# A change to a kernel

A Trainium2 kernel in raw Bass. Each change is traced through the code before it is run; then its result is given, and at the end why.

## The inputs

The reference program's inputs, by name, type and shape:

~~~text
x: float32 [64, 32, 512]
itok_B_0_7: int32 [64]
itok_B_2182_4065: int32 [64]
_lenS: int32 [64]
L0_cond_W_sess: float32 [8, 32, 64]
L0_cond_b_sess: float32 [8, 64]
L0_cond_W2: float32 [64, 32]
L0_cond_b2: float32 [32]
L0_ffn_A: float32 [4, 16, 512]
L0_ffn_B: float32 [4, 512, 16]
L0_ffn_Wr: float32 [4, 512]
L1_cond_W: float32 [512, 512]
L1_cond_Wr: float32 [8, 512]
L1_cond_A: float32 [8, 16, 512]
L1_cond_B: float32 [8, 512, 16]
L1_ffn_W_base: float32 [512, 512]
L1_ffn_b_base: float32 [512]
L1_ffn_enc0: float32 [32, 512]
L1_ffn_enc1: float32 [8, 512]
L1_ffn_coefs0: float32 [3, 512, 32]
L1_ffn_coefs1: float32 [3, 512, 8]
L1_ffn_mask0: bool [3, 512, 32]
L1_ffn_mask1: bool [3, 512, 8]
~~~

## The kernel

This version passes the check below. Parts that the changes do not touch are left out, as marked.

~~~python
from contextlib import ExitStack
import numpy as np
import concourse.bass as bass
from concourse import mybir
class Tile:
    def __init__(self, n, c, ring, total):
        self.n, self.c, self.ring, self.total = n, c, ring, total
        self.slot = c % ring
    def __add__(self, d):
        return Tile(self.n, self.c + d, self.ring, self.total)
    def __sub__(self, d):
        return self + (-d)
# ... lines 13 to 15 left out
    def count(self, per_tile=1, more=0):
        if self.n is None:
            return per_tile * self.c + more
        return self.n * (per_tile * self.ring) + (per_tile * self.c + more)
    def round(self, per_round, more=0):
        if self.n is None:
            return per_round * (self.c // self.ring) + more
        return self.n * per_round + (per_round * (self.c // self.ring) + more)
    def after(self, d):
        return self.n is not None or self.c >= d
def run_tiles(eng, ring, total, first, last, body):
    head = 2 * ring - 1
    rounds = (total - 2 - head) // ring
    stop = head + rounds * ring
    for c in range(first, head):
        body(Tile(None, c, ring, total))
    with eng.Fori(0, rounds) as n:
        for c in range(head, head + ring):
            body(Tile(n, c, ring, total))
    for c in range(stop, last + 1):
        body(Tile(None, c, ring, total))
def adaln_ffn(nc, x, session_ids, seq_lens, channel_counts, W_sess, b_sess, W2, b2, A0, B0, Wr0,
              W, Wr1, A1, B1, W_base, b_base, enc0, enc1, coefs0, coefs1, mask0, mask1, dft, out):
    fp32, f32r = mybir.dt.float32, mybir.dt.float32r
    i32, u8 = mybir.dt.int32, mybir.dt.uint8
    ALU = mybir.AluOpType
    ACT = mybir.ActivationFunctionType
    X = mybir.AxisListType.X
    ds = bass.ds
    NB, C, T = x.shape
    S, _, H = W_sess.shape
    P = 128
    QB = P // C
    NT = NB // QB
    NC = T // P
    E0, R = A0.shape[0], A0.shape[1]
    E1 = A1.shape[0]
    D = T
    K0, K1 = E0 * R, E1 * R
    NM = K0 + E0
    R0, R1 = enc0.shape[0], enc1.shape[0]
    RE = R0 + R1
    NE = coefs0.shape[0]
    L1C = K1 + E1
    NX = L1C + D
    HX = NX // 2
    OA = HX - L1C
    LANG_BIAS, SCALE0, SCALE1, NEG = 5.0, 4.0, 2.0, -3.0e38
# ... lines 64 to 66 left out
    with ctx:
        def sb(name, shape, dt=fp32):
            return ctx.enter_context(nc.sbuf_tensor(name, shape, dt))
        def sem(name):
            return ctx.enter_context(nc.semaphore(name))
        bank = [ctx.enter_context(nc.psum_tensor(f"bank{k}", [P, 512], fp32)) for k in range(8)]
        ident = sb("ident", [P, P])
        delta = sb("delta", [P, C])
# ... lines 75 to 81 left out
        rev1 = sb("rev1", [P, E1])
        lane1 = sb("lane1", [P, E1])
        id_b = sb("id_b", [P, NB], i32)
        cc_b = sb("cc_b", [P, NB], i32)
        sl_b = sb("sl_b", [P, NB], i32)
        id_tok = sb("id_tok", [P, NT])
# ... lines 88 to 100 stand in the diff
        routers = sb("routers", [NM + E1, D])
        routersT = sb("routersT", [P, NC, NM + E1])
        w_nat = sb("w_nat", [P, NC, D])
# ... lines 104 to 117 stand in the diff
        mxh = sb("mxh", [P, NC, NX], f32r)
        mxl = sb("mxl", [P, NC, NX], f32r)
        bmh = sb("bmh", [P, NX], f32r)
        bml = sb("bml", [P, NX], f32r)
# ... lines 122 to 124 left out
        xn = sb("xn", [P, 2, T])
        xh = [sb(f"xh{k}", [P, T], f32r) for k in range(2)]
        xl = [sb(f"xl{k}", [P, T], f32r) for k in range(2)]
        wbh = [sb(f"wbh{k}", [P, QB, H], f32r) for k in range(2)]
        wbl = [sb(f"wbl{k}", [P, QB, H], f32r) for k in range(2)]
        hact = sb("hact", [P, 2, 2, T])
        ysum = sb("ysum", [P, 2, NC, QB, C])
        y0 = sb("y0", [P, 2, NC, QB, C])
        mid = sb("mid", [P, NT, NM])
        r0 = [sb(f"r0_{k}", [P, NT, E0]) for k in range(7)]
        s0 = [sb(f"s0_{k}", [P, NT]) for k in range(8)]
        gates0 = sb("gates0", [P, NT, E0])
# ... lines 137 to 140 left out
        gm = sb("gm", [P, 3, 2, K0])
        gmt = [sb(f"gmt{k}", [P, P], f32r) for k in range(3)]
# ... lines 143 to 145 left out
        r1 = [sb(f"r1_{k}", [P, E1]) for k in range(8)]
        s1 = [sb(f"s1_{k}", [P, 1]) for k in range(9)]
        o_sb = sb("o_sb", [P, 3, D])
        lens_in, sess_in, bsess_in, w2_in, b2_in = map(sem, ("lens_in", "sess_in", "bsess_in", "w2_in", "b2_in"))
        routers_in, coef_in, dft_in, enc_in = map(sem, ("routers_in", "coef_in", "dft_in", "enc_in"))
# ... lines 151 to 158 stand in the diff
        xh_ready, xl_ready, wb_ready = sem("xh_ready"), sem("xl_ready"), sem("wb_ready")
        a_done, h_ready = sem("a_done"), sem("h_ready")
        y_done, ysum_ready, y0_ready = sem("y_done"), sem("ysum_ready"), sem("y0_ready")
        mid_done, mid_saved = sem("mid_done"), sem("mid_saved")
        g_done, g_saved, wb_done, wb_saved = sem("g_done"), sem("g_saved"), sem("wb_done"), sem("wb_saved")
        a1t_done, a1t_saved, m1_done, m1_saved = sem("a1t_done"), sem("a1t_saved"), sem("m1_done"), sem("m1_saved")
        mx_ready, mxh_ready, mxl_ready, wr1_saved = sem("mx_ready"), sem("mxh_ready"), sem("mxl_ready"), sem("wr1_saved")
        m2_done, m2h_ready, m2l_ready = sem("m2_done"), sem("m2h_ready"), sem("m2l_ready")
        bm_done, bmh_ready, bml_ready = sem("bm_done"), sem("bmh_ready"), sem("bml_ready")
        route0, gap0_ready, exp0_ready, gates0_ready = sem("route0"), sem("gap0_ready"), sem("exp0_ready"), sem("gates0_ready")
        x2_in = [sem(f"x2_in{k}") for k in range(3)]
        xt_done, xth_ready, xtl_ready = sem("xt_done"), sem("xth_ready"), sem("xtl_ready")
        gm_ready, gmt_done, gmth_ready, gmtl_ready = sem("gm_ready"), sem("gmt_done"), sem("gmth_ready"), sem("gmtl_ready")
        l1_done, route1, gap1_ready, exp1_ready = sem("l1_done"), sem("route1"), sem("gap1_ready"), sem("exp1_ready")
        gh_ready, ght_done, ghth_ready, ghtl_ready = sem("gh_ready"), sem("ght_done"), sem("ghth_ready"), sem("ghtl_ready")
        out_done, out_saved, half_saved, gate1 = sem("out_done"), sem("out_saved"), sem("half_saved"), sem("gate1")
        stored = [sem(f"stored{k}") for k in range(3)]
# ... lines 176 to 181 stand in the diff
            sp.dma_start(id_b[:, :], session_ids.partition_broadcast(P)).then_inc(lens_in, 16)
            sp.dma_start(cc_b[:, :], channel_counts.partition_broadcast(P)).then_inc(lens_in, 16)
            sp.dma_start(sl_b[:, :], seq_lens.partition_broadcast(P)).then_inc(lens_in, 16)
            sp.dma_start(w_sess[:, :, :], W_sess.rearrange("(j s) c h -> (s c) j h", j=2)).then_inc(sess_in, 16)
            sp.dma_start(routers[0:K0, :], A0.rearrange("e r t -> (e r) t")).then_inc(routers_in, 16)
            sp.dma_start(routers[K0:NM, :], Wr0).then_inc(routers_in, 16)
            sp.dma_start(routers[NM:NM + E1, :], Wr1).then_inc(routers_in, 16)
            def load(t):
                if not t.real:
                    return
                if t.after(2):
                    sp.wait_ge(xl_ready, t.count(1, -1))
# ... lines 194 to 206 left out
            def step(t):
                load2(t + 2)
                store(t - 2)
# ... lines 210 to 213 left out
        def _(pool):
# ... lines 215 to 233 left out
            g.affine_select(out=quad[:, :], in_=quad[:, :], compare_op=ALU.is_ge, fill=0.0,
                            base=0, pattern=[[-C, QB]], channel_multiplier=1).then_inc(zeroed, 1)
            pool.wait_ge(zeroed, 4 + QB)
            g.affine_select(out=quad[:, :], in_=quad[:, :], compare_op=ALU.is_ge, fill=0.0,
                            base=C - 1, pattern=[[C, QB]], channel_multiplier=-1).then_inc(zeroed, 1)
            g.affine_select(out=ident[:, :], in_=ident[:, :], compare_op=ALU.not_equal, fill=1.0,
                            base=0, pattern=[[-1, P]], channel_multiplier=1).then_inc(ident_ready, 1)
            g.memset(w2_blk[:, :], 0.0).then_inc(zeroed, 1)
            g.memset(enc[:, :], 0.0).then_inc(zeroed, 1)
            g.memset(wsum[:, :, :], 0.0).then_inc(zeroed, 1)
            pool.wait_ge(zeroed, 8 + QB)
            pool.dma_start(w2_blk[0:H, 0:C], W2).then_inc(w2_in, 16)
# ... lines 246 to 270 stand in the diff
                pool.wait_ge(ysum_ready, t.count(1, 1))
                if t.after(2):
                    pool.wait_ge(mid_done, t.count(1, -1))
                g.tensor_tensor(y0[:, t.slot, :, :, :], ysum[:, t.slot, :, :, :],
# ... lines 275 to 316 stand in the diff
                    act.wait_ge(a_done, t.count(2, j + 1))
                    if t.after(2) and j == 0:
# ... lines 319 to 347 stand in the diff
                    if u.after(3):
# ... lines 349 to 364 stand in the diff
            v = nc.vector
            dve.wait_ge(consts, 5)
            v.tensor_scalar(quad_tmp[:, 0:1], p_col[:, :], float(C), None, ALU.is_ge).then_inc(prep, 1)
            dve.wait_ge(prep, 1)
            for q in range(2, QB):
                src, dst = (quad_tmp[:, q % 2:q % 2 + 1], quad_tmp[:, (q + 1) % 2:(q + 1) % 2 + 1])
                if q == QB - 1:
                    dst = quad_no[:, :]
                v.scalar_tensor_tensor(dst, p_col[:, :], float(C * q), src, ALU.is_ge, ALU.add).then_inc(prep, 1)
                dve.wait_ge(prep, q)
            v.scalar_tensor_tensor(in_quad[:, :], quad_no[:, :], -float(C), p_col[:, :], ALU.mult, ALU.add).then_inc(prep, 1)
            dve.wait_ge(lens_in, 48)
            for j in range(2):
                v.tensor_scalar(id_eq[:, j, :], id_b[:, :], -float(j * S // 2), quad_no[:, :], ALU.add,
                                ALU.is_equal).then_inc(prep, 1)
# ... lines 380 to 421 stand in the diff
                if u.real:
                    dve.wait_ge(xh_ready, u.count(1, 1))
                    v.tensor_tensor(xl[u.slot][:, :], xn[:, u.slot, :], xh[u.slot][:, :].bitcast(fp32),
                                    ALU.subtract).then_inc(xl_ready, 1)
                u = t - 1
                if u.real:
                    dve.wait_ge(y_done, u.count(1, 1))
                    if u.after(2):
                        dve.wait_ge(y0_ready, u.count(1, -1))
                    v.tensor_tensor(ysum[:, u.slot, :, :, :].rearrange("p k b c -> p (k b) c"),
                                    bank_y[u.slot][:, :].rearrange("p (n c) -> p n c", c=C),
                                    b2_b[:, :].unsqueeze(1).to_broadcast([P, NC * QB, C]), ALU.add).then_inc(ysum_ready, 1)
                u = t - 2
                if u.real:
                    dve.wait_ge(mid_done, u.count(1, 1))
                    v.tensor_copy(mid[:, ds(u.count(), 1), :].squeeze(1), bank_mid[:, 0:NM]).then_inc(mid_saved, 1)
            run_tiles(dve, 2, NT, -1, NT + 1, step)
            done = [0]
            def then(ins, s):
                done[0] += 1
                ins.then_inc(s, 1)
                dve.wait_ge(s, done[0])
# ... lines 444 to 447 left out
            def over(s):
                return s[:, :].unsqueeze(2).to_broadcast(wide)
            def first_max(values, top, eq, ranked, best, hot):
                then(v.tensor_reduce(top[:, :], values, X, ALU.max), route0)
                then(v.tensor_tensor(eq[:, :, :], values, over(top), ALU.is_equal), route0)
                then(v.tensor_tensor(ranked[:, :, :], eq[:, :, :], rev, ALU.mult), route0)
                then(v.tensor_reduce(best[:, :], ranked[:, :, :], X, ALU.max), route0)
                then(v.tensor_tensor(hot[:, :, :], ranked[:, :, :], over(best), ALU.is_equal), route0)
            first_max(logits, s0[0], r0[0], r0[1], s0[1], r0[2])
# ... lines 457 to 467 stand in the diff
            dve.wait_ge(a1t_saved, 1)
            dve.wait_ge(wr1_saved, 1)
            for d in range(NC):
                dve.wait_ge(m1_saved, d + 1)
                diag = mx[:, d, L1C + d * P:L1C + (d + 1) * P]
                v.tensor_tensor(diag, diag, ident[:, :], ALU.add).then_inc(mx_ready, 1)
            for d in range(NC):
                dve.wait_ge(mxh_ready, d + 1)
                v.tensor_tensor(mxl[:, d, :], mx[:, d, :], mxh[:, d, :].bitcast(fp32), ALU.subtract).then_inc(mxl_ready, 1)
            dve.wait_ge(m2h_ready, 1)
# ... lines 478 to 488 stand in the diff
                n = [0]
                def then1(ins):
# ... lines 491 to 497 stand in the diff
                then1(v.scalar_tensor_tensor(w, l, top, rev1[:, :], ALU.is_equal, ALU.mult))
                then1(v.tensor_reduce(best, w, X, ALU.max))
                then1(v.tensor_scalar(hot1, w, best, None, ALU.is_equal))
# ... lines 501 to 524 stand in the diff
                                bank_1[:, 0:K1].rearrange("p (e r) -> p e r", e=E1),
                                gate.unsqueeze(2).to_broadcast([P, E1, R]), ALU.mult).then_inc(gh_ready, 1)
            def step2(t):
                u = t - 1
                if u.real:
                    route(u)
                u = t + 1
                if u.real:
# ... lines 533 to 545 stand in the diff
                    if u.after(3):
                        dve.wait_ge(stored[u.slot], u.round(16))
# ... lines 548 to 575 stand in the diff
            mm(bank[7][:, 0:NB], b_sess2[:, :, :].rearrange("s a h -> s (a h)"), one_hot[:, :],
               start=True, stop=True).then_inc(hbias_done, 1)
            pe.wait_ge(routers_in, 48)
            pe.wait_ge(ident_ready, 1)
            n = NM + E1
# ... lines 581 to 621 stand in the diff
                last = mm(bank[5][:, :], wsum[:, k, :], dft_sb[:, k, :], start=(k == 0), stop=(k == NC - 1))
            last.then_inc(g_done, 1)
            pe.wait_ge(wbase_in, 16)
            pe.wait_ge(enc_in, 32)
            pe.wait_ge(g_saved, 1)
            for m in range(NC):
                if m >= 2:
                    pe.wait_ge(wb_saved, m - 1)
                mm(bank[6 + m % 2][:, :], enc[:, m * P:(m + 1) * P], g_t[:, :], start=True, stop=False)
                for k in range(NC):
                    last = mm(bank[6 + m % 2][:, k * P:(k + 1) * P], wbase_nat[:, k, m * P:(m + 1) * P], ident[:, :],
                              start=False, stop=(k == NC - 1))
                last.then_inc(wb_done, 1)
            pe.wait_ge(a1_in, 16)
# ... lines 636 to 641 stand in the diff
                for m in range(NC):
                    last = mm(bank[d][:, :], w_nat[:, m, d * P:(d + 1) * P], wb_t[:, m, :], start=(m == 0), stop=(m == NC - 1))
                last.then_inc(m1_done, 1)
            pe.wait_ge(b_scaled, 3)
            pe.wait_ge(mid_saved, NT)
            for m in range(NC):
                last = mm(bank[4][:, :], b1_scaled[:, m, :], wb_t[:, m, :], start=(m == 0), stop=(m == NC - 1))
            last.then_inc(m2_done, 1)
            pe.wait_ge(mx_ready, NC)
# ... lines 651 to 662 stand in the diff
                    pe.wait_ge(x2_in[u.slot], u.round(16, 16))
                    if u.after(1):
                        pe.wait_ge(xtl_ready, u.count())
# ... lines 666 to 671 stand in the diff
                    b_0, b_1 = slots[u.slot]
                    for lhs, rhs in ((ght_h, m2h), (ght_h, m2l), (ght_l, m2h)):
                        mm(b_0[:, L1C:HX], lhs[u.slot][:, :], rhs[:, 0:OA], start=False, stop=False, skip_group_check=True)
                        last = mm(b_1[:, 0:HX], lhs[u.slot][:, :], rhs[:, OA:D], start=False, stop=False, skip_group_check=True)
# ... lines 676 to 681 stand in the diff
                    for k in range(NC):
                        for part, (lhs, rhs) in enumerate(((xth, mxh), (xth, mxl), (xtl, mxh))):
                            for h in range(2):
                                mm(slots[u.slot][h][:, 0:HX], lhs[u.slot][:, k, :], rhs[:, k, h * HX:(h + 1) * HX],
                                   start=(k == 0 and part == 0), stop=False)
# ... lines 687 to 710 stand in the diff
        "L1_ffn_b_base", "L1_ffn_enc0", "L1_ffn_enc1", "L1_ffn_coefs0", "L1_ffn_coefs1", "L1_ffn_mask0", "L1_ffn_mask1"]
def half_irfft(n):
    t = np.arange(n)
# ... lines 714 to 734 left out
~~~

## The check

Each version is built for the chip and then run in the instruction-level simulator with its race detector on. The run must end, and the outputs must be finite and agree with the reference within bounds. A version can fail by a data race, a semaphore race, a deadlock, NaN or inf, wrong values, a read of memory that it has not written, or a refusal by the build. The simulator fills memory that was never written with NaN and refuses most reads of bytes that still belong to an earlier tile.

## Change 1, to the kernel above

~~~diff
--- before.py
+++ after.py
@@ -88,13 +88,12 @@
         t_mask = sb("t_mask", [P, NC, NB])
         id_eq = sb("id_eq", [P, 2, NB])
         id_sel = sb("id_sel", [P, 2, NB])
-        select = sb("select", [P, 2 * NB, C])
+        select = sb("select", [P, 2 * NB, C], f32r)
         one_hot = sb("one_hot", [S, NB])
         w_sess = sb("w_sess", [P, 2, H])
+        w_sess2 = sb("w_sess2", [P, 2, 2, H], f32r)
         b_sess2 = sb("b_sess2", [S, 2, H])
-        w_sel = sb("w_sel", [P, NT, H])
-        w_selh = sb("w_selh", [P, NT, H], f32r)
-        w_sell = sb("w_sell", [P, NT, H])
+        w_sel = sb("w_sel", [P, NT, 2, H])
         h_bias = sb("h_bias", [P, NB // 2])
         w2_blk = sb("w2_blk", [P, 2 * C])
         b2_b = sb("b2_b", [P, C])
@@ -104,14 +103,14 @@
         wbase_nat = sb("wbase_nat", [P, NC, D])
         dft_sb = sb("dft_sb", [P, NC, D])
         enc = sb("enc", [P, D])
-        coef = sb("coef", [P, NE, NC, RE])
-        mask = sb("mask", [P, NE, NC, RE], u8)
+        coef = sb("coef", [P, NE * NC, RE])
+        mask = sb("mask", [P, NE * NC, RE], u8)
         wsum = sb("wsum", [P, NC, P])
         g_t = sb("g_t", [P, D])
         wb_t = sb("wb_t", [P, NC, D])
         a1_nat = sb("a1_nat", [P, D])
-        b1_t = sb("b1_t", [P, NC, K1])
-        b0_t = sb("b0_t", [P, NC, K0])
+        b1_t = sb("b1_t", [P, E1 * NC, R])
+        b0_t = sb("b0_t", [P, E0 * NC, R])
         b0_dup = sb("b0_dup", [P, NC, 2, K0])
         b1_scaled = sb("b1_scaled", [P, NC, K1])
         mx = sb("mx", [P, NC, NX])
@@ -151,8 +150,9 @@
         wbase_in, w_in, a1_in, b1_in, b0_in, bias_in = map(sem, ("wbase_in", "w_in", "a1_in", "b1_in", "b0_in", "bias_in"))
         zeroed, consts, ident_ready = sem("zeroed"), sem("consts"), sem("ident_ready")
         prep, select_ready, bias_hot = sem("prep"), sem("select_ready"), sem("bias_hot")
+        id_sel_ready = sem("id_sel_ready")
         wsel_done, hbias_done, routers_done = sem("wsel_done"), sem("hbias_done"), sem("routers_done")
-        wsel_saved, wsel_split, hbias_saved = sem("wsel_saved"), sem("wsel_split"), sem("hbias_saved")
+        wsess_split, wsel_saved, hbias_saved = sem("wsess_split"), sem("wsel_saved"), sem("hbias_saved")
         routersT_saved, wsum_ready, b_scaled = sem("routersT_saved"), sem("wsum_ready"), sem("b_scaled")
         wsum_step = sem("wsum_step")
         x1_in = [sem(f"x1_in{k}") for k in range(2)]
@@ -176,6 +176,13 @@
         bank_a, bank_y, bank_mid = bank[0:2], bank[2:4], bank[4]
         slots = [(bank[0], bank[1]), (bank[2], bank[3]), (bank[4], bank[5])]
         bank_g, bank_x = bank[6], bank[7]
+        bank_bm = bank[5], bank[3]
+        def select_part(engine, k):
+            n = NB // 2
+            return engine.tensor_tensor(
+                select[:, k * n:(k + 1) * n, :],
+                id_sel[:, :, :].rearrange("p j b -> p (j b)")[:, k * n:(k + 1) * n].unsqueeze(2).to_broadcast([P, n, C]),
+                delta[:, :].unsqueeze(1).to_broadcast([P, n, C]), ALU.mult)
         block = ctx.enter_context(nc.Block())
         @block.sync
         def _(sp):
@@ -246,25 +253,25 @@
             pool.dma_start(w2_blk[H:2 * H, C:2 * C], W2).then_inc(w2_in, 16)
             pool.dma_start(enc[0:R0, :], enc0).then_inc(enc_in, 16)
             pool.dma_start(enc[R0:RE, :], enc1).then_inc(enc_in, 16)
-            pool.wait_ge(b0_in, 16 * NC)
+            pool.wait_ge(id_sel_ready, 2)
+            select_part(g, 2).then_inc(select_ready, 1)
+            select_part(g, 3).then_inc(select_ready, 1)
+            pool.wait_ge(b0_in, 16)
             for k in range(2):
-                g.tensor_scalar(b0_dup[:, :, k, :], b0_t[:, :, :], SCALE0, None, ALU.mult).then_inc(b_scaled, 1)
-            pool.wait_ge(b1_in, 16 * NC)
-            g.tensor_scalar(b1_scaled[:, :, :], b1_t[:, :, :], SCALE1, None, ALU.mult).then_inc(b_scaled, 1)
-            def split_x(t):
+                g.tensor_scalar(b0_dup[:, :, k, :].rearrange("p k (e r) -> p k e r", e=E0),
+                                b0_t[:, :, :].rearrange("p (e k) r -> p k e r", e=E0), SCALE0, None, ALU.mult).then_inc(b_scaled, 1)
+            def spread_w(t):
                 if not t.real:
                     return
                 if t.after(2):
                     pool.wait_ge(a_done, t.count(2, -2))
-                pool.wait_ge(x1_in[t.slot], t.round(16, 16))
                 if t.n is None and t.c == 0:
-                    pool.wait_ge(wsel_split, 4)
+                    pool.wait_ge(wsel_saved, 4)
                 shape = [P, QB, H]
                 on = quad[:, :].unsqueeze(2).to_broadcast(shape)
-                for dst, src in ((wbh[t.slot], w_selh[:, :, :].bitcast(fp32)), (wbl[t.slot], w_sell[:, :, :])):
-                    g.tensor_tensor(dst[:, :, :], src[:, ds(t.count(), 1), :].to_broadcast(shape), on,
+                for part, dst in enumerate((wbh, wbl)):
+                    g.tensor_tensor(dst[t.slot][:, :, :], w_sel[:, ds(t.count(), 1), part, :].to_broadcast(shape), on,
                                     ALU.mult).then_inc(wb_ready, 1)
-                g.tensor_copy(xh[t.slot][:, :], xn[:, t.slot, :]).then_inc(xh_ready, 1)
             def mask_y(t):
                 if not t.real:
                     return
@@ -275,42 +282,59 @@
                                 t_mask[:, :, ds(t.count(QB), QB)].unsqueeze(3).to_broadcast([P, NC, QB, C]),
                                 ALU.mult).then_inc(y0_ready, 1)
             def step(t):
-                split_x(t + 1)
+                spread_w(t + 1)
                 mask_y(t - 1)
             run_tiles(pool, 2, NT, -1, NT + 1, step)
-            for d in range(NC):
-                pool.wait_ge(mx_ready, d + 1)
-                g.tensor_copy(mxh[:, d, :], mx[:, d, :]).then_inc(mxh_ready, 1)
+            def gate_l0(t):
+                if not t.real:
+                    return
+                if t.after(3):
+                    pool.wait_ge(gmt_done, t.count(1, -2))
+                shape = [P, 2, E0, R]
+                g.tensor_tensor(gm[:, t.slot, :, :].rearrange("p a (e r) -> p a e r", e=E0),
+                                mid[:, ds(t.count(), 1), 0:K0].rearrange("p a (e r) -> p a e r", e=E0).to_broadcast(shape),
+                                gates0[:, ds(t.count(), 1), :].unsqueeze(3).to_broadcast(shape),
+                                ALU.mult).then_inc(gm_ready, 1)
+            pool.wait_ge(gates0_ready, 1)
+            run_tiles(pool, 3, NT, -2, NT + 1, lambda t: gate_l0(t + 2))
         @block.scalar
         def _(act):
             a = nc.scalar
             act.dma_start(b_sess2[:, 0, :], b_sess).then_inc(bsess_in, 16)
             act.dma_start(b_sess2[:, 1, :], b_sess).then_inc(bsess_in, 16)
             act.dma_start(b2_b[:, :], b2.partition_broadcast(P)).then_inc(b2_in, 16)
-            for e in range(NE):
-                act.dma_start(coef[:, e, :, 0:R0], coefs0[e].rearrange("(k p) r -> p k r", p=P)).then_inc(coef_in, 16)
-                act.dma_start(coef[:, e, :, R0:RE], coefs1[e].rearrange("(k p) r -> p k r", p=P)).then_inc(coef_in, 16)
-                act.dma_start(mask[:, e, :, 0:R0], mask0[e].rearrange("(k p) r -> p k r", p=P)).then_inc(coef_in, 16)
-                act.dma_start(mask[:, e, :, R0:RE], mask1[e].rearrange("(k p) r -> p k r", p=P)).then_inc(coef_in, 16)
-            for k in range(NC):
-                act.dma_start(b0_t[:, k, :].rearrange("p (e r) -> p e r", e=E0),
-                              B0[:, k * P:(k + 1) * P, :].rearrange("e p r -> p e r")).then_inc(b0_in, 16)
-                act.dma_start(b1_t[:, k, :].rearrange("p (e r) -> p e r", e=E1),
-                              B1[:, k * P:(k + 1) * P, :].rearrange("e p r -> p e r")).then_inc(b1_in, 16)
+            for dst, src in ((coef, (coefs0, coefs1)), (mask, (mask0, mask1))):
+                act.dma_start(dst[:, :, 0:R0], src[0].rearrange("e (k p) r -> p (e k) r", p=P)).then_inc(coef_in, 16)
+                act.dma_start(dst[:, :, R0:RE], src[1].rearrange("e (k p) r -> p (e k) r", p=P)).then_inc(coef_in, 16)
             act.dma_start(dft_sb[:, :, :], dft.rearrange("(k p) n -> p k n", p=P)).then_inc(dft_in, 16)
             act.dma_start(wbase_nat[:, :, :], W_base.rearrange("(k p) n -> p k n", p=P)).then_inc(wbase_in, 16)
             act.dma_start(w_nat[:, :, :], W.rearrange("(k p) n -> p k n", p=P)).then_inc(w_in, 16)
+            act.dma_start(b0_t[:, :, :], B0.rearrange("e (k p) r -> p (e k) r", p=P)).then_inc(b0_in, 16)
+            act.dma_start(b1_t[:, :, :], B1.rearrange("e (k p) r -> p (e k) r", p=P)).then_inc(b1_in, 16)
             act.dma_start(a1_nat[:, :], A1.rearrange("e r d -> (e r) d")).then_inc(a1_in, 16)
             act.dma_start(bias_b[:, :], b_base.partition_broadcast(P)).then_inc(bias_in, 16)
-            for k in range(2):
+            for k in range(4):
                 act.wait_ge(wsel_done, k + 1)
-                a.activation(w_sel[:, k * 8:(k + 1) * 8, :], bank[5 + k][:, :], ACT.Copy).then_inc(wsel_saved, 1)
+                a.activation(w_sel[:, k * 4:(k + 1) * 4, :, :].rearrange("p g a h -> p (g a h)"), bank[k][:, :],
+                             ACT.Copy).then_inc(wsel_saved, 1)
             act.wait_ge(hbias_done, 1)
             for k in range(2):
                 a.activation(h_bias[k * H:(k + 1) * H, :], bank[7][k * H:(k + 1) * H, k:NB:2],
                              ACT.Copy).then_inc(hbias_saved, 1)
             act.wait_ge(hbias_saved, 2)
+            act.wait_ge(g_done, 1)
+            a.activation(g_t[:, :], bank[5][:, :], ACT.Copy).then_inc(g_saved, 1)
+            for m in range(NC):
+                act.wait_ge(wb_done, m + 1)
+                a.activation(wb_t[:, m, :], bank[6 + m % 2][:, :], ACT.Copy).then_inc(wb_saved, 1)
+            act.wait_ge(a1t_done, 1)
+            a.activation(mx[:, :, 0:K1], bank[5][:, :].rearrange("p (k n) -> p k n", k=NC), ACT.Copy).then_inc(a1t_saved, 1)
+            def split_x(t):
+                act.wait_ge(x1_in[t.slot], t.round(16, 16))
+                a.activation(xh[t.slot][:, :], xn[:, t.slot, :], ACT.Copy).then_inc(xh_ready, 1)
             def gelu(t):
+                if (t + 2).real and not t.real:
+                    split_x(t + 2)
                 if not t.real:
                     return
                 for j in range(2):
@@ -319,29 +343,28 @@
                         act.wait_ge(y_done, t.count(1, -1))
                     a.activation(hact[:, t.slot, j, :], bank_a[j][:, :], ACT.Gelu,
                                  bias=h_bias[:, ds(t.count(2, j), 1)]).then_inc(h_ready, 1)
-            run_tiles(act, 2, NT, 0, NT - 1, gelu)
-            act.wait_ge(g_done, 1)
-            a.activation(g_t[:, :], bank[5][:, :], ACT.Copy).then_inc(g_saved, 1)
+                if (t + 2).real:
+                    split_x(t + 2)
+            run_tiles(act, 2, NT, -2, NT - 1, gelu)
             act.wait_ge(gap0_ready, 1)
-            a.activation(s0[5][:, :], s0[4][:, :], ACT.Exp).then_inc(exp0_ready, 1)
-            for m in range(NC):
-                act.wait_ge(wb_done, m + 1)
-                a.activation(wb_t[:, m, :], bank[6 + m % 2][:, :], ACT.Copy).then_inc(wb_saved, 1)
-            act.wait_ge(a1t_done, 1)
-            a.activation(mx[:, :, 0:K1], bank[5][:, :].rearrange("p (k n) -> p k n", k=NC), ACT.Copy).then_inc(a1t_saved, 1)
+            a.activation(s0[5][:, :], s0[4][:, :], ACT.Sigmoid, scale=-1.0).then_inc(exp0_ready, 1)
+            a.activation(s0[6][:, :], s0[4][:, :], ACT.Sigmoid).then_inc(exp0_ready, 1)
             for d in range(NC):
                 act.wait_ge(m1_done, d + 1)
                 a.activation(mx[:, d, L1C:NX], bank[d][:, :], ACT.Copy).then_inc(m1_saved, 1)
+                act.wait_ge(mx_ready, d + 1)
+                a.activation(mxh[:, d, :], mx[:, d, :], ACT.Copy).then_inc(mxh_ready, 1)
             act.wait_ge(m2_done, 1)
             a.activation(m2h[:, :], bank[4][:, :], ACT.Copy).then_inc(m2h_ready, 1)
             for k in range(2):
                 act.wait_ge(bm_done, k + 1)
-                a.activation(bmh[:, k * HX:(k + 1) * HX], bank[5 + k][:, 0:HX], ACT.Copy).then_inc(bmh_ready, 1)
+                a.activation(bmh[:, k * HX:(k + 1) * HX], bank_bm[k][:, 0:HX], ACT.Copy).then_inc(bmh_ready, 1)
             def step(t):
                 u = t - 1
                 if u.real:
                     act.wait_ge(gap1_ready, u.count(1, 1))
-                    a.activation(s1[3][:, :], s1[2][:, :], ACT.Exp).then_inc(exp1_ready, 1)
+                    a.activation(s1[5][:, :], s1[2][:, :], ACT.Sigmoid, scale=-1.0).then_inc(exp1_ready, 1)
+                    a.activation(s1[6][:, :], s1[2][:, :], ACT.Sigmoid).then_inc(exp1_ready, 1)
                 u = t + 1
                 if u.real:
                     act.wait_ge(xt_done, u.count(1, 1))
@@ -349,16 +372,16 @@
                         act.wait_ge(l1_done, u.count(1, -2))
                     a.activation(xth[u.slot][:, :, :], bank_x[:, :].rearrange("p (k n) -> p k n", k=NC),
                                  ACT.Copy).then_inc(xth_ready, 1)
+                u = t + 1
+                if u.real:
+                    act.wait_ge(gmt_done, u.count(1, 1))
+                    a.activation(gmt[u.slot][:, :], bank_g[:, P:2 * P], ACT.Copy).then_inc(gmth_ready, 1)
                 u = t - 1
                 if u.real:
                     act.wait_ge(ght_done, u.count(1, 1))
                     if u.after(3):
                         act.wait_ge(out_done, u.count(1, -2))
                     a.activation(ght_h[u.slot][:, :], bank_g[:, 0:P], ACT.Copy).then_inc(ghth_ready, 1)
-                u = t + 1
-                if u.real:
-                    act.wait_ge(gmt_done, u.count(1, 1))
-                    a.activation(gmt[u.slot][:, :], bank_g[:, P:2 * P], ACT.Copy).then_inc(gmth_ready, 1)
             run_tiles(act, 3, NT, -1, NT + 1, step)
         @block.vector
         def _(dve):
@@ -380,42 +403,39 @@
             dve.wait_ge(prep, QB + 2)
             for j in range(2):
                 v.scalar_tensor_tensor(id_sel[:, j, :], cc_b[:, :], in_quad[:, :], id_eq[:, j, :], ALU.is_gt,
-                                       ALU.mult).then_inc(prep, 1)
-            dve.wait_ge(prep, QB + 4)
+                                       ALU.mult).then_inc(id_sel_ready, 1)
+            dve.wait_ge(sess_in, 16)
+            v.tensor_copy(w_sess2[:, :, 0, :], w_sess[:, :, :]).then_inc(wsess_split, 1)
+            dve.wait_ge(id_sel_ready, 2)
             dve.wait_ge(zeroed, 5 + QB)
-            for k in range(4):
-                n = NB // 2
-                v.tensor_tensor(select[:, k * n:(k + 1) * n, :],
-                                id_sel[:, :, :].rearrange("p j b -> p (j b)")[:, k * n:(k + 1) * n].unsqueeze(2).to_broadcast([P, n, C]),
-                                delta[:, :].unsqueeze(1).to_broadcast([P, n, C]), ALU.mult).then_inc(select_ready, 1)
+            select_part(v, 0).then_inc(select_ready, 1)
+            dve.wait_ge(wsess_split, 1)
+            v.tensor_tensor(w_sess2[:, :, 1, :], w_sess[:, :, :], w_sess2[:, :, 0, :].bitcast(fp32),
+                            ALU.subtract).then_inc(wsess_split, 1)
+            select_part(v, 1).then_inc(select_ready, 1)
             v.tensor_scalar(one_hot[:, :], id_b[0:S, :], p_col[0:S, :], None, ALU.is_equal).then_inc(bias_hot, 1)
             for k in range(NC):
                 v.tensor_scalar(t_mask[:, k, :], sl_b[:, :], t_col[:, k:k + 1], None, ALU.is_gt).then_inc(prep, 1)
-            dve.wait_ge(coef_in, 64 * NE)
-            v.tensor_tensor(coef[:, :, :, :].rearrange("p e k r -> p (e k r)"), coef[:, :, :, :].rearrange("p e k r -> p (e k r)"),
-                            mask[:, :, :, :].rearrange("p e k r -> p (e k r)"), ALU.mult).then_inc(wsum_step, 1)
+            dve.wait_ge(coef_in, 64)
+            v.tensor_tensor(coef[:, :, :], coef[:, :, :], mask[:, :, :], ALU.mult).then_inc(wsum_step, 1)
             dve.wait_ge(wsum_step, 1)
             dve.wait_ge(zeroed, 8 + QB)
-            v.tensor_tensor(wsum[:, :, 0:RE], coef[:, 0, :, :], coef[:, 1, :, :], ALU.add).then_inc(wsum_step, 1)
+            v.tensor_tensor(wsum[:, :, 0:RE], coef[:, 0:NC, :], coef[:, NC:2 * NC, :], ALU.add).then_inc(wsum_step, 1)
             for e in range(2, NE):
                 dve.wait_ge(wsum_step, e)
-                v.tensor_tensor(wsum[:, :, 0:RE], wsum[:, :, 0:RE], coef[:, e, :, :], ALU.add).then_inc(wsum_step, 1)
-            for k in range(2):
-                dve.wait_ge(wsel_saved, k + 1)
-                v.tensor_copy(w_selh[:, k * 8:(k + 1) * 8, :], w_sel[:, k * 8:(k + 1) * 8, :]).then_inc(wsel_split, 1)
-            dve.wait_ge(wsel_split, 2)
-            for k in range(2):
-                v.tensor_tensor(w_sell[:, k * 8:(k + 1) * 8, :], w_sel[:, k * 8:(k + 1) * 8, :],
-                                w_selh[:, k * 8:(k + 1) * 8, :].bitcast(fp32), ALU.subtract).then_inc(wsel_split, 1)
+                v.tensor_tensor(wsum[:, :, 0:RE], wsum[:, :, 0:RE], coef[:, e * NC:(e + 1) * NC, :], ALU.add).then_inc(wsum_step, 1)
             dve.wait_ge(routers_done, 1)
             v.tensor_copy(routersT[:, :, :], bank_mid[:, 0:NC * (NM + E1)].rearrange("p (k n) -> p k n", k=NC)).then_inc(routersT_saved, 1)
+            dve.wait_ge(b1_in, 16)
+            v.tensor_scalar(b1_scaled[:, :, :].rearrange("p k (e r) -> p k e r", e=E1),
+                            b1_t[:, :, :].rearrange("p (e k) r -> p k e r", e=E1), SCALE1, None, ALU.mult).then_inc(b_scaled, 1)
             for q in range(QB):
                 v.tensor_copy(id_tok[q * C:(q + 1) * C, :], id_b[q * C:(q + 1) * C, q:NB:QB]).then_inc(prep, 1)
-            dve.wait_ge(prep, 2 * QB + 4 + NC)
+            dve.wait_ge(prep, 2 * QB + 2 + NC)
             dve.wait_ge(b2_in, 16)
             v.tensor_tensor(lang[:, :, :], id_tok[:, :].unsqueeze(2).to_broadcast([P, NT, E1]),
                             lane1[:, :].unsqueeze(1).to_broadcast([P, NT, E1]), ALU.is_equal).then_inc(prep, 1)
-            dve.wait_ge(prep, 2 * QB + 4 + NC + 1)
+            dve.wait_ge(prep, 2 * QB + 3 + NC)
             v.tensor_scalar(lang[:, :, :], lang[:, :, :], LANG_BIAS, None, ALU.mult).then_inc(prep, 1)
             def step(t):
                 u = t + 1
@@ -457,11 +477,8 @@
             then(v.scalar_tensor_tensor(r0[3][:, :, :], r0[2][:, :, :], NEG, logits, ALU.mult, ALU.add), route0)
             first_max(r0[3][:, :, :], s0[2], r0[0], r0[1], s0[3], r0[4])
             v.tensor_tensor(s0[4][:, :], s0[2][:, :], s0[0][:, :], ALU.subtract).then_inc(gap0_ready, 1)
-            dve.wait_ge(exp0_ready, 1)
-            then(v.tensor_scalar(s0[6][:, :], s0[5][:, :], 1.0, None, ALU.add), route0)
-            then(v.reciprocal(s0[7][:, :], s0[6][:, :]), route0)
-            then(v.tensor_tensor(s0[6][:, :], s0[5][:, :], s0[7][:, :], ALU.mult), route0)
-            then(v.tensor_tensor(r0[5][:, :, :], r0[2][:, :, :], over(s0[7]), ALU.mult), route0)
+            dve.wait_ge(exp0_ready, 2)
+            then(v.tensor_tensor(r0[5][:, :, :], r0[2][:, :, :], over(s0[5]), ALU.mult), route0)
             then(v.tensor_tensor(r0[6][:, :, :], r0[4][:, :, :], over(s0[6]), ALU.mult), route0)
             v.tensor_tensor(gates0[:, :, :], r0[5][:, :, :], r0[6][:, :, :], ALU.add).then_inc(gates0_ready, 1)
             v.tensor_copy(mx[:, :, K1:L1C], routersT[:, :, NM:NM + E1]).then_inc(wr1_saved, 1)
@@ -478,11 +495,10 @@
             v.tensor_tensor(m2l[:, :], bank[4][:, :], m2h[:, :].bitcast(fp32), ALU.subtract).then_inc(m2l_ready, 1)
             for k in range(2):
                 dve.wait_ge(bmh_ready, k + 1)
-                v.tensor_tensor(bml[:, k * HX:(k + 1) * HX], bank[5 + k][:, 0:HX],
+                v.tensor_tensor(bml[:, k * HX:(k + 1) * HX], bank_bm[k][:, 0:HX],
                                 bmh[:, k * HX:(k + 1) * HX].bitcast(fp32), ALU.subtract).then_inc(bml_ready, 1)
-            dve.wait_ge(gates0_ready, 1)
             dve.wait_ge(bias_in, 16)
-            ROUTE1 = 11
+            ROUTE1 = 12
             def route(t):
                 dve.wait_ge(l1_done, t.count(1, 1))
                 bank_1 = slots[t.slot][0]
@@ -491,7 +507,7 @@
                     n[0] += 1
                     ins.then_inc(route1, 1)
                     dve.wait_ge(route1, t.count(ROUTE1, n[0]))
-                l, w, hot1, l2, w2_, hot2, gate = (r1[k][:, :] for k in range(7))
+                l, w, hot1, l2, w2_, hot2, gate, hot2g = (r1[k][:, :] for k in range(8))
                 top, best, gap, ex, den, g1, g2, top2, best2 = (s1[k][:, :] for k in range(9))
                 then1(v.tensor_tensor(l, bank_1[:, K1:L1C], lang[:, ds(t.count(), 1), :].squeeze(1), ALU.add))
                 then1(v.tensor_reduce(top, l, X, ALU.max))
@@ -501,24 +517,13 @@
                 then1(v.scalar_tensor_tensor(l2, hot1, NEG, l, ALU.mult, ALU.add))
                 then1(v.tensor_reduce(top2, l2, X, ALU.max))
                 v.tensor_tensor(gap, top2, top, ALU.subtract).then_inc(gap1_ready, 1)
-                v.scalar_tensor_tensor(w2_, l2, top2, rev1[:, :], ALU.is_equal, ALU.mult).then_inc(route1, 1)
-                dve.wait_ge(exp1_ready, t.count(1, 1))
-                v.tensor_scalar(den, ex, 1.0, None, ALU.add).then_inc(route1, 1)
-                n[0] += 2
-                dve.wait_ge(route1, t.count(ROUTE1, n[0]))
-                v.tensor_reduce(best2, w2_, X, ALU.max).then_inc(route1, 1)
-                v.reciprocal(g1, den).then_inc(route1, 1)
-                n[0] += 2
+                then1(v.scalar_tensor_tensor(w2_, l2, top2, rev1[:, :], ALU.is_equal, ALU.mult))
+                then1(v.tensor_reduce(best2, w2_, X, ALU.max))
+                then1(v.tensor_scalar(hot2, w2_, best2, None, ALU.is_equal))
+                dve.wait_ge(exp1_ready, t.count(2, 2))
+                then1(v.tensor_scalar(hot2g, hot2, g2, None, ALU.mult))
+                then1(v.scalar_tensor_tensor(gate, hot1, g1, hot2g, ALU.mult, ALU.add))
                 assert n[0] == ROUTE1
-                dve.wait_ge(route1, t.count(ROUTE1, n[0]))
-                m = [0]
-                def then2(ins):
-                    m[0] += 1
-                    ins.then_inc(gate1, 1)
-                    dve.wait_ge(gate1, t.count(3, m[0]))
-                then2(v.tensor_tensor(g2, ex, g1, ALU.mult))
-                then2(v.tensor_scalar(hot2, w2_, best2, g2, ALU.is_equal, ALU.mult))
-                then2(v.scalar_tensor_tensor(gate, hot1, g1, hot2, ALU.mult, ALU.add))
                 if t.after(3):
                     dve.wait_ge(ght_done, t.count(1, -2))
                 v.tensor_tensor(gh[:, t.slot, :].rearrange("p (e r) -> p e r", e=E1),
@@ -533,13 +538,6 @@
                     dve.wait_ge(xth_ready, u.count(1, 1))
                     v.tensor_tensor(xtl[u.slot][:, :, :], bank_x[:, :].rearrange("p (k n) -> p k n", k=NC),
                                     xth[u.slot][:, :, :].bitcast(fp32), ALU.subtract).then_inc(xtl_ready, 1)
-                    if u.after(3):
-                        dve.wait_ge(gmt_done, u.count(1, -2))
-                    shape = [P, 2, E0, R]
-                    v.tensor_tensor(gm[:, u.slot, :, :].rearrange("p a (e r) -> p a e r", e=E0),
-                                    mid[:, ds(u.count(), 1), 0:K0].rearrange("p a (e r) -> p a e r", e=E0).to_broadcast(shape),
-                                    gates0[:, ds(u.count(), 1), :].unsqueeze(3).to_broadcast(shape),
-                                    ALU.mult).then_inc(gm_ready, 1)
                 u = t - 2
                 if u.real:
                     dve.wait_ge(out_done, u.count(1, 1))
@@ -548,28 +546,28 @@
                     b_0, b_1 = slots[u.slot]
                     v.tensor_tensor(o_sb[:, u.slot, 0:OA], b_0[:, L1C:HX], bias_b[:, 0:OA], ALU.add).then_inc(half_saved, 1)
                     v.tensor_tensor(o_sb[:, u.slot, OA:D], b_1[:, 0:HX], bias_b[:, OA:D], ALU.add).then_inc(out_saved, 1)
+                u = t + 1
+                if u.real:
+                    dve.wait_ge(gmth_ready, u.count(1, 1))
+                    v.tensor_tensor(gmt[u.slot][K0:2 * K0, :], bank_g[K0:2 * K0, P:2 * P],
+                                    gmt[u.slot][K0:2 * K0, :].bitcast(fp32), ALU.subtract).then_inc(gmtl_ready, 1)
                 u = t - 1
                 if u.real:
                     dve.wait_ge(ghth_ready, u.count(1, 1))
                     v.tensor_tensor(ght_l[u.slot][:, :], bank_g[:, 0:P], ght_h[u.slot][:, :].bitcast(fp32),
                                     ALU.subtract).then_inc(ghtl_ready, 1)
-                u = t + 1
-                if u.real:
-                    dve.wait_ge(gmth_ready, u.count(1, 1))
-                    v.tensor_tensor(gmt[u.slot][K0:2 * K0, :], bank_g[K0:2 * K0, P:2 * P],
-                                    gmt[u.slot][K0:2 * K0, :].bitcast(fp32), ALU.subtract).then_inc(gmtl_ready, 1)
             run_tiles(dve, 3, NT, -1, NT + 1, step2)
         @block.tensor
         def _(pe):
             mm = nc.tensor.matmul
-            pe.wait_ge(sess_in, 16)
+            pe.wait_ge(wsess_split, 2)
             pe.wait_ge(select_ready, 4)
             for t in range(NT):
                 for j in range(2):
-                    last = mm(bank[5 + t // 8][:, (t % 8) * H:(t % 8 + 1) * H],
+                    last = mm(bank[t // 4][:, (t % 4) * 2 * H:(t % 4 + 1) * 2 * H],
                               select[:, j * NB + t * QB:j * NB + (t + 1) * QB, :].rearrange("p b c -> p (b c)"),
-                              w_sess[:, j, :], start=(j == 0), stop=(j == 1))
-                if t % 8 == 7:
+                              w_sess2[:, j, :, :].rearrange("p a h -> p (a h)"), start=(j == 0), stop=(j == 1))
+                if t % 4 == 3:
                     last.then_inc(wsel_done, 1)
             pe.wait_ge(bsess_in, 32)
             pe.wait_ge(bias_hot, 1)
@@ -581,41 +579,6 @@
             for k in range(NC):
                 last = nc.tensor.transpose(bank_mid[:, k * n:(k + 1) * n], routers[:, k * P:(k + 1) * P], ident[0:n, 0:n])
             last.then_inc(routers_done, 1)
-            pe.wait_ge(w2_in, 32)
-            pe.wait_ge(routersT_saved, 1)
-            def step(t):
-                u = t
-                if u.real:
-                    pe.wait_ge(xl_ready, u.count(1, 1))
-                    pe.wait_ge(wb_ready, u.count(2, 2))
-                    for j in range(2):
-                        wh = wbh[u.slot][:, 2 * j:2 * j + 2, :].rearrange("p b h -> p (b h)")
-                        wl = wbl[u.slot][:, 2 * j:2 * j + 2, :].rearrange("p b h -> p (b h)")
-                        if u.after(1):
-                            pe.wait_ge(h_ready, u.count(2, j - 1))
-                        mm(bank_a[j][:, :], wh, xh[u.slot][:, :], start=True, stop=False)
-                        mm(bank_a[j][:, :], wh, xl[u.slot][:, :], start=False, stop=False)
-                        mm(bank_a[j][:, :], wl, xh[u.slot][:, :], start=False, stop=True).then_inc(a_done, 1)
-                u = t - 1
-                if u.real:
-                    if u.after(2):
-                        pe.wait_ge(ysum_ready, u.count(1, -1))
-                    for j in range(2):
-                        pe.wait_ge(h_ready, u.count(2, j + 1))
-                        for k in range(NC):
-                            last = mm(bank_y[u.slot][:, k * P + j * 2 * C:k * P + (j + 1) * 2 * C],
-                                      hact[:, u.slot, j, k * P:(k + 1) * P], w2_blk[:, :], start=True, stop=True)
-                    last.then_inc(y_done, 1)
-                u = t - 2
-                if u.real:
-                    pe.wait_ge(y0_ready, u.count(1, 1))
-                    if u.after(1):
-                        pe.wait_ge(mid_saved, u.count())
-                    for k in range(NC):
-                        last = mm(bank_mid[:, 0:NM], y0[:, u.slot, k, :, :].rearrange("p b c -> p (b c)"),
-                                  routersT[:, k, 0:NM], start=(k == 0), stop=(k == NC - 1))
-                    last.then_inc(mid_done, 1)
-            run_tiles(pe, 2, NT, 0, NT + 1, step)
             pe.wait_ge(dft_in, 16)
             pe.wait_ge(wsum_step, NE)
             for k in range(NC):
@@ -636,6 +599,42 @@
             for k in range(NC):
                 last = nc.tensor.transpose(bank[5][:, k * P:(k + 1) * P], a1_nat[:, k * P:(k + 1) * P], ident[:, :])
             last.then_inc(a1t_done, 1)
+            pe.wait_ge(w2_in, 32)
+            pe.wait_ge(routersT_saved, 1)
+            pe.wait_ge(wsel_saved, 4)
+            def step(t):
+                u = t
+                if u.real:
+                    pe.wait_ge(xl_ready, u.count(1, 1))
+                    pe.wait_ge(wb_ready, u.count(2, 2))
+                    for j in range(2):
+                        wh = wbh[u.slot][:, 2 * j:2 * j + 2, :].rearrange("p b h -> p (b h)")
+                        wl = wbl[u.slot][:, 2 * j:2 * j + 2, :].rearrange("p b h -> p (b h)")
+                        if u.after(1):
+                            pe.wait_ge(h_ready, u.count(2, j - 1))
+                        mm(bank_a[j][:, :], wh, xh[u.slot][:, :], start=True, stop=False)
+                        mm(bank_a[j][:, :], wh, xl[u.slot][:, :], start=False, stop=False)
+                        mm(bank_a[j][:, :], wl, xh[u.slot][:, :], start=False, stop=True).then_inc(a_done, 1)
+                u = t - 1
+                if u.real:
+                    if u.after(2):
+                        pe.wait_ge(ysum_ready, u.count(1, -1))
+                    for j in range(2):
+                        pe.wait_ge(h_ready, u.count(2, j + 1))
+                        for k in range(NC):
+                            last = mm(bank_y[u.slot][:, k * P + j * 2 * C:k * P + (j + 1) * 2 * C],
+                                      hact[:, u.slot, j, k * P:(k + 1) * P], w2_blk[:, :], start=True, stop=True)
+                    last.then_inc(y_done, 1)
+                u = t - 2
+                if u.real:
+                    pe.wait_ge(y0_ready, u.count(1, 1))
+                    if u.after(1):
+                        pe.wait_ge(mid_saved, u.count())
+                    for k in range(NC):
+                        last = mm(bank_mid[:, 0:NM], y0[:, u.slot, k, :, :].rearrange("p b c -> p (b c)"),
+                                  routersT[:, k, 0:NM], start=(k == 0), stop=(k == NC - 1))
+                    last.then_inc(mid_done, 1)
+            run_tiles(pe, 2, NT, 0, NT + 1, step)
             pe.wait_ge(w_in, 16)
             pe.wait_ge(wb_saved, NC)
             for d in range(NC):
@@ -651,12 +650,9 @@
             pe.wait_ge(a1t_saved, 1)
             for h in range(2):
                 for d in range(NC):
-                    last = mm(bank[5 + h][:, 0:HX], b0_dup[:, d, :, :].rearrange("p a n -> p (a n)"),
+                    last = mm(bank_bm[h][:, 0:HX], b0_dup[:, d, :, :].rearrange("p a n -> p (a n)"),
                               mx[:, d, h * HX:(h + 1) * HX], start=(d == 0), stop=(d == NC - 1))
                 last.then_inc(bm_done, 1)
-            pe.wait_ge(bml_ready, 2)
-            pe.wait_ge(m2l_ready, 1)
-            pe.wait_ge(mxl_ready, NC)
             def step2(t):
                 u = t + 1
                 if u.real:
@@ -666,6 +662,13 @@
                     for k in range(NC):
                         last = nc.tensor.transpose(bank_x[:, k * P:(k + 1) * P], xs[:, u.slot, k * P:(k + 1) * P], ident[:, :])
                     last.then_inc(xt_done, 1)
+                u = t + 1
+                if u.real:
+                    pe.wait_ge(gm_ready, u.count(1, 1))
+                    if u.after(3):
+                        pe.wait_ge(ghtl_ready, u.count(1, -2))
+                    nc.tensor.transpose(bank_g[:, P:2 * P], gm[:, u.slot, :, :].rearrange("p a n -> p (a n)"),
+                                        ident[:, :]).then_inc(gmt_done, 1)
                 u = t - 2
                 if u.real:
                     pe.wait_ge(ghtl_ready, u.count(1, 1))
@@ -676,6 +679,8 @@
                     last.then_inc(out_done, 1)
                 u = t
                 if u.real:
+                    if u.n is None and u.c == 0:
+                        pe.wait_ge(mxl_ready, NC)
                     pe.wait_ge(xtl_ready, u.count(1, 1))
                     if u.after(3):
                         pe.wait_ge(out_saved, u.count(1, -2))
@@ -687,24 +692,20 @@
                 u = t - 1
                 if u.real:
                     pe.wait_ge(gh_ready, u.count(1, 1))
-                    if (u + 1).real:
-                        pe.wait_ge(gmtl_ready, u.count(1, 2))
+                    if (u + 2).real:
+                        pe.wait_ge(gmtl_ready, u.count(1, 3))
                     nc.tensor.transpose(bank_g[:, 0:P], gh[:, u.slot, :], ident[:, :]).then_inc(ght_done, 1)
                 u = t
                 if u.real:
                     pe.wait_ge(gmtl_ready, u.count(1, 1))
+                    if u.n is None and u.c == 0:
+                        pe.wait_ge(bml_ready, 2)
+                        pe.wait_ge(m2l_ready, 1)
                     for rhs in (bmh, bml):
                         for h in range(2):
                             last = mm(slots[u.slot][h][:, 0:HX], gmt[u.slot][:, :], rhs[:, h * HX:(h + 1) * HX],
                                       start=False, stop=(rhs is bml))
                     last.then_inc(l1_done, 1)
-                u = t + 1
-                if u.real:
-                    pe.wait_ge(gm_ready, u.count(1, 1))
-                    if u.after(2):
-                        pe.wait_ge(ghtl_ready, u.count(1, -1))
-                    nc.tensor.transpose(bank_g[:, P:2 * P], gm[:, u.slot, :, :].rearrange("p a n -> p (a n)"),
-                                        ident[:, :]).then_inc(gmt_done, 1)
             run_tiles(pe, 3, NT, -1, NT + 1, step2)
 _INS = ["x", "itok_B_0_7", "itok_B_2182_4065", "_lenS", "L0_cond_W_sess", "L0_cond_b_sess", "L0_cond_W2", "L0_cond_b2",
         "L0_ffn_A", "L0_ffn_B", "L0_ffn_Wr", "L1_cond_W", "L1_cond_Wr", "L1_cond_A", "L1_cond_B", "L1_ffn_W_base",
~~~

### Trace

**Step 1, the hunks.**
- Allocation: `select` becomes f32r, `w_sess2` is new, `w_sel` is `[P, NT, 2, H]`, and `w_selh` and `w_sell` go. `coef`, `mask`, `b0_t` and `b1_t` get merged `(e k)` axes.
- Semaphores: `id_sel_ready` and `wsess_split` are added, `wsel_split` is removed. `bank_bm` is banks 5 and 3.
- Pool: takes half of `select`, runs `spread_w`, loses the `xh` and `mxh` copies, and gains `gate_l0`.
- ScalarE: fewer DMAs, four `w_sel` copies from banks 0 to 3, the g/wb/a1t copies before the first pipeline, `split_x`, Sigmoid pairs, `mxh`, and `gmt` ahead of `ght_h`.
- VectorE: `w_sess2` split, new `prep` counts, `b1_scaled`, `ROUTE1 = 12`, `gm` removed, `gmtl` ahead of `ghtl`.
- TensorE: f32r selection into banks 0 to 3, g/wb/a1t before the first pipeline, bm in banks 5 and 3, `mxl`/`bml` waits moved to tile 0, and the `gm` transpose moved from the end of `step2` to near its start.

**Step 2, sizes.** `w_sel` takes 16 banks-quarters: `bank[t // 4]` with `(t % 4) * 2 * H` filling 512 columns gives H = 64 and NT = 16. SBUF loses 8 KiB per partition and gains about 5 KiB, so it shrinks.

**Step 3, `prep` counts.** Is a wait now too high? Increments are 1, then QB−2, then 1, then 2 for `id_eq`: QB+2. With `t_mask` (NC) and `id_tok` (QB) the sum is 2·QB+2+NC, the new wait; `lang` makes it 2·QB+3+NC. Both printed waits agree. Lines 444 to 447 are left out.

**Step 4, selection.** `select_ready` gets two increments from each of two engines, and PE waits for 4, which needs all of them. Pool reads `id_sel` after `pool.wait_ge(id_sel_ready, 2)` and `delta` after `zeroed` reached 8+QB. `w_sess2` part 1 reads part 0 after `wsess_split` 1. One row is selected per channel, so the high part stays exact and `wbh` and `wbl` receive high and low parts. `spread_w` waits `wsel_saved` 4 at tile 0. `start` on a later tile clears bits in a bank whose earlier groups are complete, so nothing is lost.

**Step 5, merged loads.** `coef_in` gets four DMAs, 64, as waited. Index e·NC+k is what `coef[:, e * NC:(e + 1) * NC, :]` takes. `b0_t` and `b1_t` use `"p (e k) r -> p k e r"` against `"p k (e r) -> p k e r"`: same element order. `b_scaled` is 2 from Pool plus 1 from VectorE, waited as 3.

**Step 6, early banks.** Bank 7 holds h_bias, and wb writes it at m=1. PE waits `g_saved`, and ScalarE produces that after `act.wait_ge(hbias_saved, 2)`. Bank 5 goes from g to a1t under the same `g_saved`. The pipeline's banks 0 to 3 follow `pe.wait_ge(wsel_saved, 4)`, bank 4 follows `routersT_saved`.

**Step 7, `split_x`.** run_tiles with ring 2: head 3, rounds 5, stop 13. At t=−2 and −1 tiles 0 and 1 are split; at t=0, tile 2 after `a_done` 2, when PE has finished with `xh[0]`. In the loop the largest t is 12, so t+2=14 exists. At t=13 tile 15 is split, and then none. `xl` of tile t+2 follows `xh_ready`, hence also that `a_done`. `load` waits `xl_ready`, which follows both readers of `xn`.

**Step 8, `mx`, bm.** ScalarE waits `mx_ready` d+1 before `mxh`; VectorE needs only `m1_saved` d+1, incremented just before, so there is no cycle. Bank 3 is written by bm after `mx_ready` NC, which implies `m1_saved` NC. It is reused by tile 1, after `bml_ready` 2 was waited at tile 0. `mxl` and `m2l` are waited before their first use as well.

**Step 9, routing.** `then1` calls: seven up to `top2`, then `w2_`, `best2`, `hot2`, `hot2g`, `gate`: 12. `s1[5]` and `s1[6]` are `g1` and `g2`, and sigmoid(−gap) is 1/(1+e^gap). `exp1_ready` is 2 per tile, waited as `t.count(2, 2)`.

**Step 10, `gate_l0`.** `gates0_ready` precedes it. Tile 3 waits `gmt_done` 1, freeing slot 0. Tiles 0, 1 and 2 wait for nothing more, so `gm_ready` may reach 3 early.

**Step 11, bank 6.** Columns P:2P are written by the `gm` transpose and read by ScalarE (`gmt`) and VectorE (`gmtl`). Columns 0:P serve `gh`. The Trainium skill's PSUM page says that different engines on one bank and quadrant must be guarded by bank, with a semaphore, and that the hardware does not arbitrate.
Steady state, step t: gmT(t+1) waits `ghtl_ready` `u.count(1, -2)`, which covers the gh tile t−2 transposed one step before. ghT(t−1) waits `gmtl_ready` `u.count(1, 3)`, which is t+2 and so covers gm tile t+1. Does gmT(t+1) also follow the readers of gm tile t? At t=5 yes: ghT(3) in step 4 waited `gmtl_ready` 6, covering tile 5. At the end, ghT(13) in step 14 waited 16, so ghT(14) and ghT(15) are safe.

**Step 12, the first trips.** At t=−1 PE transposes x(0) and gm(0); no other branch is real. At t=0:
- x(1): waits `x2_in` and `xtl_ready`, `u.count()` = 1.
- gm(1): waits `gm_ready` 2, and `u.after(3)` is false. Then it writes `bank_g[:, P:2 * P]`.
The `gmtl_ready` 1 wait, under `u = t`, stands further down the same step. The old code had the gm transpose after that line.

Can `xtl_ready` 1 or `gm_ready` 2 imply that tile 0 has been read? VectorE at its t=−1 issues xtl(0), and only later `dve.wait_ge(gmth_ready, u.count(1, 1))` with the read of `bank_g[K0:2 * K0, P:2 * P]`. ScalarE issues xth(0), then the copy of all of `bank_g[:, P:2 * P]`. So `xtl_ready` 1 implies xth(0) and nothing about either read. `gm_ready` 2 comes from Pool, which waits for no `gmt_done` yet.

So gmT(1) overwrites the same bytes with no ordering against the ScalarE and VectorE reads of tile 0. VectorE starts gmtl(0) right after xtl(0), while PE, released by the same xtl(0), has four transposes and then gmT(1). Step 1 repeats it: gm(2) follows only `xtl_ready` 2, and step 0 waited `gmtl_ready` 1, not 2. At t=2 ghT(0) of step 1 has waited `gmtl_ready` 3, and the hole closes.

**Step 13, deadlock in `step2`.** ghT(t−1) needs gmtl(t+1), which VectorE issues after route(t−1) and out(t−2). PE issues l1 of t−1 a step earlier and out(t−2) before ghT, so the chain advances.

**Step 14, forecast.** Everything before the second pipeline is expected to be ordered. The fault expected first is the write of gm tile 1 into bank 6 against the unordered reads of tile 0, which a race detector should report whatever the timing. Wrong values would be only a consequence of it. The main doubt lies in the lines left out.

Verdict before the run: it fails with a data race (chance of passing: 6 in 100).

### Result

The version failed with a data race.

~~~text
PsumBankConflict: PSUM bank conflict (core 0): PE WRITE(bank6) and the earlier Activation READ(bank6) both use PSUM bank 6, partitions 0-31, and nothing orders them: the earlier instruction is Activation instruction #89 and engine PE is only synchronized with Activation instructions through #88.
Prior Instruction I-580 : ACT Activation wait:S[gmt_done]>=1 out=[dt.float32r@gmt0_set:[[128, 128], [1, 128]]] in=[dt.float32@bank6_set+128:[[512, 128], [1, 128]], 0, 1, 0] func=ActivationFunctionType.Copy  update:S[gmth_ready]++1
Current Instruction I-1785 :  PE Matmult wait:S[gm_ready]>=2 out=[dt.float32@bank6_set+128:[[512, 128], [1, 128]]] in=[dt.float32@ident_set:[[128, 128], [1, 128]], dt.float32@gm_set+128:[[384, 128], [1, 128]]] start_tensor_calc=True stop_tensor_calc=True is_transpose=True tile_size=(128, 128) tile_position=(0, 0)  update:S[gmt_done]++1
~~~

## Trying a fix

Step 12 found this fault: I-1785 is the transpose of gm tile 1 (`gm_ready` 2), I-580 ScalarE's copy of tile 0 from bank 6. A repair can make PE wait for the previous tile's `gmtl_ready`, which covers both readers; tile 2's transpose needs the same order.

~~~diff
--- before.py
+++ after.py
@@ -666,4 +666,6 @@
                 if u.real:
                     pe.wait_ge(gm_ready, u.count(1, 1))
+                    if u.after(1):
+                        pe.wait_ge(gmtl_ready, u.count())
                     if u.after(3):
                         pe.wait_ge(ghtl_ready, u.count(1, -2))
~~~

For tile u the wait is for u increments, so VectorE has finished tile u−1, and it began only after ScalarE's `gmth_ready`. No cycle is expected: `gmtl` of tile t is issued in VectorE's step t−1 and needs nothing from PE's step t. Later steps already had this order through the `gh` transpose. No space or count changes. The remaining doubt is a second fault hidden behind the first, or one in left-out lines. Chance of passing: 85 in 100.

The patched version passed the check.

The pass confirms that the wait orders tiles 1 and 2 behind tile 0's and tile 1's readers and causes no deadlock; the patched version was not run on a chip. It cures the fault. From tile 3 on the wait repeats an order already held. For two tiles, TensorE's later work, such as tile 0's x matmuls, now queues behind those reads. Moving only the transpose back would not do: `pe.wait_ge(gmtl_ready, u.count(1, 3))` before the `gh` transpose would then wait for a gm tile that PE transposes only later, a deadlock.

## Why change 1 failed

The rule that decides the case comes from the PSUM skill page: engines that share one bank and quadrant need a semaphore between them.

Before the change the transpose stood at the end of `step2`, after `pe.wait_ge(gmtl_ready, u.count(1, 1))` for the previous tile.

A chip can be harmed (not run): by that page colliding reads mostly return wrong data, and a late read would return tile 1's values.

The trace in hindsight. Step 12 decided it, and the message names the ScalarE read.

Recounted: rounds 5 and stop 13, `prep` sums, 12 routing calls, `gmtl_ready` 16 at the end. Steps 3, 7, 9 and 11 hold on these.

The same hole for tile 2, also in step 12, has no message of its own; the patched version closes it with `gmtl_ready` 2. The patch touches nothing else, so its pass is consistent with steps 3 to 11 and 13. Step 3 left `prep` increments in unseen lines open, and that pass shows no fault there.

To carry over. When a PSUM write moves earlier in a pipelined step, list the waits it used to follow, and for the first tiles, where an `after(3)` guard is false, check that some remaining wait covers every reader of the previous tile in that bank.
